# A change to a kernel

A Trainium2 kernel in raw Bass. Each change is traced through the code before it is run; then its result is given, and at the end why.

## The inputs

From the reference program:

~~~python
kernel_name = 'mk_flamingo_gated_d1_seqx_r4_e28f19'
~~~

The reference program's inputs, by name, type and shape:

~~~text
x: float32 [4, 512, 512]
itok_BxS_13_99985: int32 [4, 512]
ctx_2048: float32 [4, 512, 512]
g_xattn: float32 [1]
g_ffn: float32 [1]
L0_ffn_gate_w: float32 [512, 1536]
L0_ffn_up_w: float32 [512, 1536]
L0_ffn_down_w: float32 [1536, 512]
L0_ffn_gate_scale: float32 [1536]
L0_ffn_up_scale: float32 [1536]
L0_ffn_down_scale: float32 [512]
~~~

## The kernel

This version passes the check below. Parts that the changes do not touch are left out, as marked.

~~~python
from contextlib import ExitStack
import concourse.bass as bass
from concourse import mybir
F32, F16, BF16, I32 = mybir.dt.float32, mybir.dt.float16, mybir.dt.bfloat16, mybir.dt.int32
ALU = mybir.AluOpType
ACT = mybir.ActivationFunctionType
AX = mybir.AxisListType
RMAX = bass.bass_isa.ReduceOp.max
ds = bass.ds
P = 128
LN_EPS = 1e-5
VOCAB, EXPERTS = 25000, 4
PER_EXPERT = VOCAB // EXPERTS
# ... lines 14 to 17 left out
def build(nc, x, token_ids, ctx, g_xattn, g_ffn, gate_w, up_w, down_w, gate_scale, up_scale, down_scale, out):
    B, S, D = x.shape
    TOK = B * S
    TILES = TOK // P
    E = ctx.shape[0]
    KC = D // P
    INNER = gate_w.shape[1]
    IC = INNER // P
    STEPS = TILES + E - 1
    GROUPS = TOK // 512
    TPG = TILES // GROUPS
# ... lines 29 to 41 left out
    ctx_v = ctx.rearrange("e (r p) d -> e p r d", p=P)
# ... lines 43 to 45 left out
    with ExitStack() as stack:
        def sb(name, shape, dt):
            return stack.enter_context(nc.sbuf_tensor(name, shape, dt))
        def sem(name):
            return stack.enter_context(nc.semaphore(name))
        xs = sb("xs", [P, TILES, D], F32)
        Mh = sb("Mh", [P, E * KC * 512], F16)
        Ml = sb("Ml", [P, E * KC * 512], F16)
        X2 = sb("X2", [P, GROUPS, 2, KC, TPG, P], F16)
        W8 = sb("W8", [P, 3 * IC, 512], BF16)
        cs = sb("cs", [P, 2, KC, D], F32)
# ... lines 57 to 60 left out
        junk = sb("junk", [P, KC * D], BF16)
# ... lines 62 to 64 left out
        xTh = sb("xTh", [P, KC * P], F16)
        xTl = sb("xTl", [P, KC * P], F16)
# ... lines 67 to 70 left out
        sg = cs[:, 0, 0:2, :]
        fuse = cs[:, 0, 2:4, :]
        fh = cs[:, 1, 0:1, :].rearrange("p a n -> p (a n)").bitcast(F16).rearrange("p (b n) -> p b n", b=2)
        fl = cs[:, 1, 1:2, :].rearrange("p a n -> p (a n)").bitcast(F16).rearrange("p (b n) -> p b n", b=2)
        last_parts = w_sum[:].bitcast(F16).rearrange("p (b n) -> p b n", b=2)
        ident = sb("ident", [P, P], F32)
# ... lines 77 to 82 left out
        step128 = sb("step128", [P, STEPS], F32)
        step_pos = sb("step_pos", [P, STEPS], F32)
# ... lines 85 to 100 left out
        row_hot = sb("row_hot", [P, TILES, P], F16)
# ... lines 102 to 104 left out
        bound = sb("bound", [P, E - 1], F32)
        past = sb("past", [P, STEPS], F32)
        past2 = sb("past2", [P, STEPS], F32)
        e_of = sb("e_of", [P, STEPS], F32)
        pos = sb("pos", [P, STEPS], F32)
        cnt = sb("cnt", [P, STEPS], F32)
        cnt2 = sb("cnt2", [P, STEPS], F32)
        cnt3 = sb("cnt3", [P, STEPS], F32)
        mask = sb("mask", [P, STEPS], F32)
# ... lines 114 to 116 left out
        walk_f = sb("walk_f", [P, STEPS], F32)
# ... lines 118 to 123 left out
        gs_rows = sb("gs_rows", [IC, P], F32)
        us_rows = sb("us_rows", [IC, P], F32)
        gs = sb("gs", [P, IC], F32)
        us = sb("us", [P, IC], F32)
        dsc = sb("dsc", [P, D], F32)
# ... lines 129 to 133 left out
        m_scale = sb("m_scale", [P, E], F32)
# ... lines 135 to 139 left out
        stats = sb("stats", [P, 4, 2, 6], F32)
        mv = sb("mv", [P, 4, 2, 2], F32)
# ... lines 142 to 155 left out
        gate_mul = sb("gate_mul", [P, IC], F32)
        up_mul0 = sb("up_mul0", [P, IC], F32)
        up_mul = sb("up_mul", [P, IC], F32)
        bank = [stack.enter_context(nc.psum_tensor(f"bank{i}", [P, 512], F32)) for i in range(8)]
        Z, HT, XT, Y, X2T, SMALL = bank[0], bank[1], bank[2], bank[3], bank[4], bank[6]
        MT_SECOND = [bank[4], bank[3], bank[5], bank[7]]
        MT_NEXT = [bank[5], bank[7], bank[4]]
        MT_FIRST = [bank[5], bank[7], bank[0], bank[1]]
        ACC = [bank[0], bank[1], bank[2], bank[3]]
        GATE = [bank[5], bank[7]]
        UP = [bank[6], bank[4]]
        M_SUM = 192
# ... lines 168 to 174 stand in the diff
        counts_done = sem("counts_done")
        rank_read = sem("rank_read")
        place_done = sem("place_done")
        row_hot_done = sem("row_hot_done")
        tile_eq_done = sem("tile_eq_done")
        tile_tok_done = sem("tile_tok_done")
        order_mm = sem("order_mm")
        order_done = sem("order_done")
# ... lines 183 to 189 stand in the diff
        ssq_done = sem("ssq_done")
        msum_done = sem("msum_done")
        mchain = sem("mchain")
        mscale_done = sem("mscale_done")
        mT_done = sem("mT_done")
        mhi_done = sem("mhi_done")
        mlo_done = sem("mlo_done")
        stats_done = sem("stats_done")
        aggregated = sem("aggregated")
        mv_done = sem("mv_done")
        ln_chain = sem("ln_chain")
# ... lines 201 to 204 left out
        xhi_done = sem("xhi_done")
        xlo_done = sem("xlo_done")
# ... lines 207 to 231 left out
        fscale_done = sem("fscale_done")
        gate_done = sem("gate_done")
        up_done = sem("up_done")
        sg_done = sem("sg_done")
        fuse_done = sem("fuse_done")
        fh_done = sem("fh_done")
        fl_done = sem("fl_done")
        down_done = sem("down_done")
        acc_done = sem("acc_done")
        acc_free = sem("acc_free")
        added = sem("added")
# ... lines 243 to 248 stand in the diff
            return v.rearrange(pat).bitcast(F32)[:, t * D:(t + 1) * D]
        def x2_part(tile, part):
            if isinstance(tile, int):
                return X2[:, tile // TPG, part, :, tile % TPG, :]
            return X2[:, ds(tile >> 2, 1), part, :, ds(tile & 3, 1), :].rearrange("p a k b i -> p (a k b) i")
        def x2_group(g, part, k):
            if isinstance(g, int):
                return X2[:, g, part, k, :, :].rearrange("p t i -> p (t i)")
            return X2[:, ds(g, 1), part, k, :, :].rearrange("p g t i -> p (g t i)")
        def slab_slot(n):
            return n % 2 if first_slab(6) <= n < EARLY else n % 4
# ... lines 260 to 284 left out
        def fuse_part(g, c, part):
            return last_parts[:, part, :] if is_last_unit(g, c) else (fh, fl)[part][:, c % 2, :]
        def xs_tile(tile):
            if isinstance(tile, int):
                return xs[:, tile, :]
            return xs[:, ds(tile, 1), :].rearrange("p a d -> p (a d)")
        def ln_col(r, which, i):
            if isinstance(r, int):
                return ln_tab[:, r, which, i:i + 1]
            return ln_tab[:, ds(r, 1), which, i:i + 1].rearrange("p a i -> p (a i)")
        block = stack.enter_context(nc.Block())
# ... lines 296 to 308 stand in the diff
                for a in range(3):
                    for k in range(2 * KC):
                        if n == gu_slab(a, k):
                            src = (gate_v if k < KC else up_v)[:, k % KC, a * 512:(a + 1) * 512]
                for c in range(IC):
# ... lines 314 to 323 stand in the diff
        def _(pool):
            g = nc.gpsimd
            g.memset(zero[:], 0.0).then_inc(consts, 1)
            g.memset(ones[:], 1.0).then_inc(consts, 1)
            g.memset(ones32[:], 1.0).then_inc(consts, 1)
            g.memset(mhalf[:], -0.5).then_inc(consts, 1)
            g.memset(ln_half[:], -0.5).then_inc(consts, 1)
            g.memset(ones64[:], 1.0).then_inc(consts, 1)
            g.iota(iota_q[:], pattern=[[1, P]], base=0, channel_multiplier=0,
                   allow_small_or_imprecise_dtypes=True).then_inc(consts, 1)
            g.iota(tok_no[:], pattern=[[1, TILES]], base=0, channel_multiplier=TILES,
                   allow_small_or_imprecise_dtypes=True).then_inc(consts, 1)
            g.iota(step128[:], pattern=[[P, STEPS]], base=0, channel_multiplier=0,
                   allow_small_or_imprecise_dtypes=True).then_inc(consts, 1)
            g.iota(step_pos[:], pattern=[[P, STEPS]], base=0, channel_multiplier=1,
# ... lines 339 to 342 left out
            g.affine_select(out=ident[:], in_=zero[:], compare_op=ALU.not_equal, fill=1.0, base=0,
                            pattern=[[-1, P]], channel_multiplier=1).then_inc(consts, 1)
            g.affine_select(out=below[:], in_=ones[:], compare_op=ALU.is_gt, fill=0.0, base=0,
                            pattern=[[1, P]], channel_multiplier=-1).then_inc(consts, 1)
            pool.wait_ge(tile_eq_done, 1)
            g.tensor_tensor(tile_tok[:], tile_eq[:], tok_no[:].unsqueeze(2).to_broadcast([P, TILES, TILES]),
                            ALU.mult).then_inc(tile_tok_done, 1)
            pool.wait_ge(order_done, 1)
            def gather(t, done):
                g.indirect_dma_start(out=xs[:, t, :], out_offset=None, in_=x_rows[:],
                                     in_offset=bass.IndirectOffsetOnAxis(ap=order[:, t:t + 1], axis=0)
                                     ).then_inc(done, 16)
            def ln_scalars(r, slot, lo, hi):
                rr = slice(r, r + 1) if isinstance(r, int) else ds(r, 1)
# ... lines 357 to 360 left out
                g.tensor_tensor(ln_tab[:, rr, lo:hi, 1], prep[:, slot:slot + 1, lo:hi, 0], ln_tab[:, rr, lo:hi, 0],
                                ALU.mult).then_inc(ln_done, 1)
            def step_scalars(s, tile):
                g.tensor_tensor(step_ln[:, ds(s, 1), :], ln_tab[:, ds(tile, 1), 0, :],
                                mask[:, ds(s, 1)].unsqueeze(2).to_broadcast([P, 1, 2]),
                                ALU.mult).then_inc(step_ln_done, 1)
# ... lines 367 to 369 left out
            for t in range(3):
                gather(t, gathered[min(t, 1)])
            ln_scalars(0, 0, 0, 1)
            pool.wait_ge(ln_done, 1)
            pool.wait_ge(mask_done, 1)
            step_scalars(0, 0)
            gather(3, gathered[2])
# ... lines 377 to 380 left out
            for t in range(4, 7):
                gather(t, gathered[3])
# ... lines 383 to 385 left out
            for t in range(7, 10):
                gather(t, gathered[4])
# ... lines 388 to 390 left out
            for t in range(10, TILES):
                gather(t, gathered[5])
            def round_slab(n, slot):
# ... lines 394 to 396 left out
                g.tensor_tensor(w_sum[:], ws[:, slot], w_big[:, slot], ALU.add).then_inc(sum_done, 1)
                pool.wait_ge(sum_done, n + 1)
                dst = W8[:, n, :] if isinstance(n, int) else W8[:, ds(n, 1), :].rearrange("p a n -> p (a n)")
                g.tensor_tensor(dst, w_sum[:], w_big[:, slot], ALU.subtract).then_inc(q_done, 1)
            def ffn_norm(i, lo, hi):
# ... lines 402 to 404 left out
                g.tensor_scalar(f_top[:, lo:hi], b_inv[:, lo:hi], 2.0 ** 15 / 512, None,
                                ALU.mult).then_inc(binv_done, 1)
# ... lines 407 to 431 left out
            for t in range(TILES):
                if t < TILES - TPG:
                    pool.wait_ge(acc_free, TPG + t + 1)
                    g.tensor_tensor(xs[:, t, :], xs[:, t, :], slab_tile(t // TPG, t % TPG),
                                    ALU.add).then_inc(added, 1)
                    pool.wait_ge(added, t + 1)
                else:
                    pool.wait_ge(added_last, t - (TILES - TPG) + 1)
                g.indirect_dma_start(out=out_rows[:], out_offset=bass.IndirectOffsetOnAxis(
                    ap=order[:, t:t + 1], axis=0), in_=xs[:, t, :], in_offset=None).then_inc(stored, 16)
            pool.wait_ge(stored, 16 * TILES)
        @block.scalar
# ... lines 444 to 453 stand in the diff
                for k in chunks:
                    act.wait_ge(mT_done, KC * e + k + 1)
                    a.activation(Mh[:, (e * KC + k) * 512:(e * KC + k + 1) * 512], banks[k % len(banks)][:],
                                 ACT.Identity, scale=m_scale[:, e:e + 1]).then_inc(mhi_done, 1)
            def normalise(s, tile):
                act.wait_ge(step_ln_done, s + 1)
                if isinstance(s, int):
                    mul, add = step_ln[:, s, 0:1], step_ln[:, s, 1:2]
                else:
                    mul, add = (step_ln[:, ds(s, 1), i:i + 1].rearrange("p a i -> p (a i)") for i in range(2))
                a.activation(xn[:], xs_tile(tile), ACT.Identity, scale=mul, bias=add).then_inc(xn_done, 1)
            def x_high(s):
                act.wait_ge(xT_done, s + 1)
                a.activation(xTh[:], XT[:], ACT.Copy, scale=X_SCALE).then_inc(xhi_done, 1)
# ... lines 468 to 483 left out
            def slab_square(n, slot, count):
                act.wait_ge(q_done, n + 1)
                if not (isinstance(count, int) and count < 2):
                    act.wait_ge(norm_done, count - 1)
                w = W8[:, n, :] if isinstance(n, int) else W8[:, ds(n, 1), :].rearrange("p a n -> p (a n)")
                a.activation(sq[:, slot, :], w, ACT.Square).then_inc(sq_done, 1)
            def scale_down(c):
                act.wait_ge(fscale_done, 1 + c // (2 * KC))
                act.wait_ge(q_done, down_slab(c) + 1)
                w = W8[:, down_slab(c), :]
                a.activation(w, w, ACT.Copy, scale=f_inv[:, c:c + 1]).then_inc(scaled, 1)
            act.wait_ge(consts, 1)
            a.activation(warm[:], zero[:, 0:1], ACT.Silu)
# ... lines 497 to 510 stand in the diff
                code = a.value_load(walk[0:1, ds(s, 1)], min_val=0, max_val=4095)
                e = code & 3
                if prev:
                    act.wait_ge(hT_done, s)
                    if lo >= 2:
                        act.wait_ge(y_done, s - 1)
                    a.activation(hTh[:], HT[:], ACT.Copy).then_inc(hhi_done, 1)
                if nxt:
                    act.wait_ge(xT_done, s + 1)
                    if lo >= 2:
                        act.wait_ge(x1_done, s - 1)
                    if lo == 0:
                        act.wait_ge(gathered[1], 32)
# ... lines 524 to 530 left out
                if 1 <= lo < E - 1:
                    expert_high(lo + 1, range(KC - 1), MT_NEXT)
# ... lines 533 to 538 left out
                if 1 <= lo < E - 1:
                    expert_high(lo + 1, [KC - 1], MT_NEXT)
# ... lines 541 to 546 left out
                if lo == 0:
                    squares(3)
# ... lines 549 to 590 left out
            x2_high(TILES - 3, XT)
# ... lines 592 to 595 left out
            x2_high(TILES - 2, XT)
# ... lines 597 to 599 left out
            x2_high(TILES - 1, XT)
# ... lines 601 to 621 left out
        def _(dve):
            v = nc.vector
            chained = [0]
            def link(ins, s_, count):
                count[0] += 1
                ins.then_inc(s_, 1)
                dve.wait_ge(s_, count[0])
            mcount = [0]
            def expert_scale(e, between=None):
                c = slice(e, e + 1)
                dve.wait_ge(msum_done, e + 1)
                src = X2T[:, 0:1] if e == 0 else SMALL[:, M_SUM + e:M_SUM + e + 1]
                link(v.tensor_scalar(m_sum[:, c], src, 2.0 ** -40, 2.0 ** 80,
                                     ALU.max, ALU.min), mchain, mcount)
                link(v.tensor_scalar(half_exp[:, c], m_sum[:, c].bitcast(I32), 24, None,
                                     ALU.arith_shift_right), mchain, mcount)
                link(v.tensor_scalar(m_exp[:, c], half_exp[:, c], -1.0, float(127 + 77), ALU.mult, ALU.add),
# ... lines 639 to 641 left out
                link(v.tensor_scalar(m_scale[:, c].bitcast(I32), m_exp[:, c], 23, None,
                                     ALU.logical_shift_left), mchain, mcount)
                link(v.reciprocal(m_inv[:, c], m_scale[:, c]), mchain, mcount)
                v.tensor_scalar(z_scale[:, c], m_inv[:, c], 1.0 / X_SCALE, None, ALU.mult)
                v.tensor_scalar(h_scale[:, c], m_scale[:, c], 2.0 ** -24 / X_SCALE, None, ALU.mult)
                v.tensor_tensor(m_inv2[:, c], m_inv[:, c], m_inv[:, c], ALU.mult).then_inc(mscale_done, 1)
            def expert_y_scale(e):
                c = slice(e, e + 1)
                dve.wait_ge(mscale_done, e + 1)
                v.scalar_tensor_tensor(out=y_scale[:, c], in0=m_inv2[:, c], scalar=tgx24[:, 0:1], in1=m_inv[:, c],
                                       op0=ALU.mult, op1=ALU.mult)
            def prepare(slot, lo, hi):
                v.tensor_scalar(prep[:, slot, lo:hi, 0], mv[:, slot, lo:hi, 0], -1.0, None, ALU.mult)
                v.tensor_scalar(prep[:, slot, lo:hi, 1], mv[:, slot, lo:hi, 1], LN_EPS, None,
                                ALU.add).then_inc(mv_done, 1)
            dve.wait_ge(ids_in, 16)
            dve.wait_ge(consts, N_CONSTS)
            for j in range(1, E):
                ins = v.tensor_scalar(cge[:, j], ids[:], float((E - j) * PER_EXPERT), None, ALU.is_ge)
            link(ins, sort_v, chained)
            v.tensor_tensor(onehot[:], cge[:, 1:E + 1, :].rearrange("p e c -> p (e c)"),
                            cge[:, 0:E, :].rearrange("p e c -> p (e c)"), ALU.subtract).then_inc(onehot_done, 1)
            dve.wait_ge(counts_done, 1)
            total = SMALL[:, 64:128]
            link(v.tensor_tensor_scan(incl[:], ones64[:], total, 0.0, ALU.mult, ALU.add), sort_v, chained)
            link(v.tensor_tensor(base[:], incl[:], total, ALU.subtract), sort_v, chained)
            v.tensor_tensor(rank_e[:], SMALL[:, 0:64], base[:], ALU.add).then_inc(rank_read, 1)
            dve.wait_ge(rank_read, 1)
            link(v.tensor_tensor(rank_m[:], rank_e[:], onehot[:], ALU.mult), sort_v, chained)
            link(v.tensor_reduce(rank_f[:], rank_m[:].rearrange("p (e c) -> p c e", e=E), AX.X, ALU.add),
                 sort_v, chained)
            link(v.tensor_copy(rank_i[:], rank_f[:]), sort_v, chained)
            v.tensor_scalar(tile_i[:], rank_i[:], 7, None, ALU.arith_shift_right)
            link(v.tensor_scalar(row_i[:], rank_i[:], P - 1, None, ALU.bitwise_and), sort_v, chained)
            v.tensor_copy(row_f[:], row_i[:])
            v.tensor_copy(tile_f[:], tile_i[:]).then_inc(place_done, 1)
            dve.wait_ge(place_done, 1)
            v.tensor_tensor(tile_eq[:], iota_q[:, 0:TILES].unsqueeze(1).to_broadcast([P, TILES, TILES]),
                            tile_f[:].unsqueeze(2).to_broadcast([P, TILES, TILES]),
                            ALU.is_equal).then_inc(tile_eq_done, 1)
            for i in range(2):
                c = slice(i * TILES // 2, (i + 1) * TILES // 2)
                v.tensor_tensor(row_hot[:, c, :], iota_q[:].unsqueeze(1).to_broadcast([P, TILES // 2, P]),
                                row_f[:, c].unsqueeze(2).to_broadcast([P, TILES // 2, P]),
                                ALU.is_equal).then_inc(row_hot_done, 1)
            def copy_order():
# ... lines 688 to 693 stand in the diff
                                      ALU.min, ALU.add)
            link(ins, sort_v, chained)
# ... lines 696 to 710 stand in the diff
                                        op0=ALU.mult, op1=ALU.add), sort_v, chained)
            link(v.scalar_tensor_tensor(out=walk_f[:, :-1], in0=tile_of[:, 1:], scalar=16.0, in1=walk_f[:, :-1],
                                        op0=ALU.mult, op1=ALU.add), sort_v, chained)
            link(v.scalar_tensor_tensor(out=walk_f[:, 1:], in0=tile_of[:, :-1], scalar=256.0, in1=walk_f[:, 1:],
                                        op0=ALU.mult, op1=ALU.add), sort_v, chained)
# ... lines 716 to 744 stand in the diff
            def tile_stats(slot, which, tile):
                return v.bn_stats(stats[:, slot, which, :], xs_tile(tile))
            def aggregate(r, slot, lo, hi):
                dve.wait_ge(stats_done, r + 1)
                if not (isinstance(r, int) and r < STATS1_LEAD):
                    dve.wait_ge(ln_done, r - 1)
                dve.nop(nofuse=True)
                for i in range(lo, hi):
                    ins = v.bn_aggr(mv[:, slot, i, :], stats[:, slot, i, :])
                ins.then_inc(aggregated, 1)
                dve.wait_ge(aggregated, r + 1)
                dve.nop(nofuse=True)
                prepare(slot, lo, hi)
            def x_low(dst, src, high, ready, n):
                dve.wait_ge(ready, n)
                return v.scalar_tensor_tensor(out=dst, in0=src, scalar=X_SCALE, in1=high, op0=ALU.mult,
                                              op1=ALU.subtract)
            def x2_low(tile, src):
                return x_low(x2_part(tile, 1), src[:].rearrange("p (k i) -> p k i", k=KC), x2_part(tile, 0),
                             x2hi_done, tile + 1)
            def h_low(s, lo):
                dve.wait_ge(hhi_done, s + 1)
                if lo >= 1:
# ... lines 768 to 781 stand in the diff
                    dve.wait_ge(xn_done, xn_reads)
                row = xs_tile(tile)
                v.scalar_tensor_tensor(out=row, in0=Y[:], scalar=y_scale[:, ds(e, 1)], in1=row,
                                       op0=ALU.mult, op1=ALU.add).then_inc(x1_done, 1)
            fcount, nread = [0], [0]
            def ffn_norms(norms, a0, a1):
                if a0 == 0:
                    dve.wait_ge(scales_done, 1)
                    dve.wait_ge(norm_done, EARLY_NORMS)
                    v.tensor_copy(late_norms[:, 0:2 * KC], SMALL[:, 4 * KC * KC:4 * KC * KC + 2 * KC])
                for a in range(a0, a1):
                    src = norms[:, (a - a0) * 2 * KC * KC:(a - a0 + 1) * 2 * KC * KC]
                    ins = v.tensor_reduce(col_ssq[:, :, a * KC:(a + 1) * KC],
                                          src.rearrange("p (w k j) -> p w j k", w=2, k=KC), AX.X, ALU.add)
                link(ins, norms_read, nread)
                c = slice(a0 * KC, a1 * KC)
                v.tensor_tensor(nn[:, c], col_ssq[:, 0, c], col_ssq[:, 1, c], ALU.mult)
                link(v.tensor_tensor(gu[:, c], gs[:, c], us[:, c], ALU.mult), fchain, fcount)
                link(v.tensor_tensor(gu2[:, c], gu[:, c], gu[:, c], ALU.mult), fchain, fcount)
                link(v.tensor_tensor(b2[:, c], nn[:, c], gu2[:, c], ALU.mult), fchain, fcount)
                v.tensor_scalar(b2c[:, c], b2[:, c], 1e-30, 1e38, ALU.max, ALU.min).then_inc(b2_done, 1)
            def ffn_scales(i, a0, a1):
                c = slice(a0 * KC, a1 * KC)
                dve.wait_ge(binv_done, i + 1)
                link(v.tensor_scalar(f_scale[:, c].bitcast(I32), f_top[:, c].bitcast(I32), POW2_MASK, None,
                                     ALU.bitwise_and), fchain, fcount)
                v.tensor_scalar(gate_mul[:, c], gs[:, c], 1.0 / X_SCALE, None, ALU.mult)
                link(v.tensor_scalar(up_mul0[:, c], us[:, c], 1.0 / X_SCALE, None, ALU.mult), fchain, fcount)
                v.tensor_tensor(up_mul[:, c], up_mul0[:, c], f_scale[:, c], ALU.mult)
                v.reciprocal(f_inv[:, c], f_scale[:, c]).then_inc(fscale_done, 1)
            def round_stats(s, lo):
                if lo == 0:
                    dve.wait_ge(gathered[3], 48)
                if lo == 3:
                    dve.wait_ge(gathered[4], 48)
                if lo == 6:
                    dve.wait_ge(gathered[5], 96)
                first, last = (0 if lo + STATS1_LEAD < TILES else 1), (2 if lo >= STATS2_LAG else 1)
                slot = lo % 2
                if first == 0:
                    ins = tile_stats(slot, 0, s + STATS1_LEAD)
                if last == 2:
                    dve.wait_ge(x1_done, s - 1)
                    ins = tile_stats(slot, 1, s - STATS2_LAG)
                ins.then_inc(stats_done, 1)
                aggregate(s + STATS1_LEAD, slot, first, last)
            def product_h(s, lo, e):
                dve.wait_ge(silu_done, s + 1)
                if lo >= 1:
                    dve.wait_ge(hT_done, s)
                v.scalar_tensor_tensor(out=h[:], in0=Z[:], scalar=h_scale[:, ds(e, 1)], in1=silu_z[:],
                                       op0=ALU.mult, op1=ALU.mult).then_inc(h_done, 1)
            def first_step(code):
                expert_low(1, range(KC), MT_SECOND)
                tile_stats(2, 0, 2).then_inc(stats_done, 1)
# ... lines 837 to 842 stand in the diff
                tile_stats(3, 0, 3).then_inc(stats_done, 1)
                aggregate(3, 3, 0, 1)
                dve.wait_ge(tanh_done, 2)
                v.tensor_scalar(tgx24[:], tgx[:], 2.0 ** 24, None, ALU.mult).then_inc(gates_done, 1)
                dve.wait_ge(gates_done, 1)
                expert_y_scale(0)
                expert_y_scale(1)
            def step(s, lo, code):
                if lo == 0:
                    return first_step(code)
                prev, nxt = lo >= 1, lo < STEPS - 1
# ... lines 854 to 863 left out
                if lo + 1 < E:
                    expert_y_scale(lo + 1)
                    expert_low(lo + 1, range(KC - 1), MT_NEXT)
                product_h(s, lo, e)
                if nxt:
                    x_low(xTl[:], XT[:], xTh[:], xhi_done, s + 2).then_inc(xlo_done, 1)
                if lo + 1 < E:
                    expert_low(lo + 1, [KC - 1], MT_NEXT)
                if lo >= X2_LAG:
                    x2_low(s - X2_LAG, X2T).then_inc(x2lo_done, 1)
                if lo == STEPS - 1:
                    ffn_norms(SMALL, 0, 2)
                if prev:
                    add_expert(s - 1, e_prev, tile_prev, s + 2 if nxt else None)
                if lo + 2 < E:
                    expert_scale(lo + 2)
# ... lines 880 to 885 stand in the diff
                step(2 * half, lo, code)
                if lo < STEPS - 1:
                    step(2 * half + 1, lo + 1, code)
            for half in range(3):
                two_steps(half, 2 * half)
            with dve.Fori(3, 6) as half:
                two_steps(half, 6)
            two_steps(6, 12)
            with dve.Fori(7, 9) as half:
                two_steps(half, 14)
            two_steps(STEPS // 2, STEPS - 1)
# ... lines 897 to 899 left out
            tile_stats(1, 1, TILES - 2).then_inc(stats_done, 1)
# ... lines 901 to 909 left out
            def unit_fuse(g, c):
# ... lines 911 to 915 left out
                v.scalar_tensor_tensor(out=fuse[:, c % 2, :], in0=UP[c % 2][:], scalar=up_mul[:, c:c + 1],
                                       in1=sg[:, c % 2, :], op0=ALU.mult, op1=ALU.mult).then_inc(fuse_done, 1)
            def unit_low(g, c):
# ... lines 919 to 922 left out
                v.tensor_tensor(fuse_part(g, c, 1), fuse[:, c % 2, :], fuse_part(g, c, 0),
                                ALU.subtract).then_inc(fl_done, 1)
            x2_low(TILES - 3, XT).then_inc(x2lo_done, 1)
# ... lines 926 to 929 left out
            tile_stats(0, 1, TILES - 1).then_inc(stats_done, 1)
            aggregate(STEPS + STATS1_LEAD + 1, 0, 1, 2)
            unit_low(0, 0)
            x2_low(TILES - 2, XT).then_inc(x2lo_done, 1)
            unit_fuse(0, 1)
            x2_low(TILES - 1, XT).then_inc(acc_free, TPG)
            unit_low(0, 1)
            late_slabs(1)
            def group(g, first, last):
# ... lines 939 to 952 left out
                for t in range(TPG):
# ... lines 954 to 957 left out
                    v.tensor_tensor(slab_tile(g, t), ACC[t][:], dsb[:], ALU.mult).then_inc(acc_free, 1)
                    if last:
                        dve.wait_ge(acc_free, TPG + g * TPG + t + 1)
                        v.tensor_tensor(xs[:, g * TPG + t, :], xs[:, g * TPG + t, :], slab_tile(g, t),
                                        ALU.add).then_inc(added_last, 1)
# ... lines 963 to 968 left out
            group(GROUPS - 1, False, True)
        @block.tensor
        def _(pe):
            t_ = nc.tensor
            def transpose4(dst, src, done):
                for k in range(KC):
                    ins = t_.matmul(dst[:, k * P:(k + 1) * P], src[:, k * P:(k + 1) * P], ident[:],
                                    is_transpose=True, start=(k == 0), stop=(k == KC - 1))
                ins.then_inc(done, 1)
            pe.wait_ge(consts, N_CONSTS)
            pe.wait_ge(onehot_done, 1)
# ... lines 980 to 986 stand in the diff
                    if e == 1 and k >= 2:
                        pe.wait_ge(mlo_done, k - 1)
                    if e >= 2 and k == 0:
                        pe.wait_ge(mlo_done, KC * e)
# ... lines 991 to 1004 stand in the diff
                dst = X2T[:, 0:1] if e == 0 else SMALL[:, M_SUM + e:M_SUM + e + 1]
                t_.matmul(dst, ones32[:], part_ssq[:, e:e + 1], start=True,
                          stop=True).then_inc(msum_done, 1)
            expert_turn(0, range(KC - 1), MT_FIRST)
            expert_sum(0)
            pe.wait_ge(tile_tok_done, 1)
            pe.wait_ge(rank_read, 1)
            for c in range(TILES):
                if c % (TILES // 2) == 0:
                    pe.wait_ge(row_hot_done, c // (TILES // 2) + 1)
                ins = t_.matmul(SMALL[:, 128:128 + TILES], row_hot[:, c, :], tile_tok[:, c, :],
                                start=(c == 0), stop=(c == TILES - 1))
            ins.then_inc(order_mm, 1)
# ... lines 1018 to 1028 stand in the diff
            def product(dst, e, high, low, done):
                n = 0
                for k in range(KC):
                    mh = Mh[:, ds(e * (KC * 512) + k * 512, 512)]
                    ml = Ml[:, ds(e * (KC * 512) + k * 512, 512)]
                    for lhs, rhs in ((high, mh), (high, ml), (low, mh)):
                        ins = t_.matmul(dst[:], lhs[:, k * P:(k + 1) * P], rhs, start=(n == 0), stop=(n == 3 * KC - 1))
                        n += 1
                ins.then_inc(done, 1)
            def turn_h(s):
                pe.wait_ge(h_done, s + 1)
                transpose4(HT, h, hT_done)
# ... lines 1041 to 1050 left out
            def step(s, lo, code):
# ... lines 1052 to 1060 left out
                pe.wait_ge(xlo_done, s + 1)
                pe.wait_ge(mlo_done, KC * (min(lo, E - 1) + 1))
                product(Z, e, xTh, xTl, z_done)
                if lo < STEPS - 1:
                    pe.wait_ge(xn_done, s + 2)
                    transpose4(XT, xn, xT_done)
                if lo == 2:
                    expert_turn(lo + 1, [KC - 1], MT_NEXT)
                if lo >= X2_LAG:
                    turn_x2(s - X2_LAG, X2T)
                if lo >= 1:
                    product_y(s - 1, e_prev)
                if lo == 1:
# ... lines 1074 to 1079 stand in the diff
                pe.wait_ge(sq_done, count + 1)
                if isinstance(n, int) and n == 0:
                    pe.wait_ge(mscale_done, E)
                for j in range(KC):
                    out_col = dst[:, col + j:col + j + 1] if isinstance(col, int) else dst[:, ds(col + j, 1)]
                    ins = t_.matmul(out_col, sq[:, slot, j * P:(j + 1) * P], ones[:, 0:1], start=True, stop=True)
                ins.then_inc(norm_done, 1)
            def two_steps(half, lo):
                code = t_.value_load(walk[0:1, ds(2 * half, 1)], min_val=0, max_val=4095)
                step(2 * half, lo, code)
                if lo < STEPS - 1:
                    step(2 * half + 1, lo + 1, code)
# ... lines 1092 to 1103 left out
            def gate_up(g, c):
# ... lines 1105 to 1107 left out
                for dst, first, free, done in ((GATE, 0, sg_done, gate_done), (UP, KC, fuse_done, up_done)):
                    if not (isinstance(g, int) and g * IC + c < 2):
                        pe.wait_ge(free, g * IC + c - 1)
                    for k in range(KC):
                        w = W8[:, gu_slab(a, first + k), j * P:(j + 1) * P]
                        for part in range(2):
                            ins = t_.matmul(dst[c % 2][:], w, x2_group(g, part, k), start=(k == 0 and part == 0),
                                            stop=(k == KC - 1 and part == 1))
                    ins.then_inc(done, 1)
            def down_tile(g, c, t):
                for part in range(2):
                    ins = t_.matmul(ACC[t][:], fuse_part(g, c, part)[:, t * P:(t + 1) * P], W8[:, down_slab(c), :],
                                    start=(c == 0 and part == 0), stop=(c == IC - 1 and part == 1))
                return ins
            def down(g, c):
# ... lines 1123 to 1125 left out
                for t in range(TPG):
                    if c == 0:
                        pe.wait_ge(acc_free, g * TPG + t + 1)
                    ins = down_tile(g, c, t)
                    if c == IC - 1 and t < TPG - 1:
                        ins.then_inc(acc_done, 1)
                ins.then_inc(down_done, 1)
            code = t_.value_load(walk_last[0:1, 0:1], min_val=0, max_val=4095)
            pe.wait_ge(hlo_done, STEPS - 1)
            turn_h(STEPS - 1)
            pe.wait_ge(xlo_done, STEPS)
            turn_x2(TILES - 3, XT)
# ... lines 1138 to 1140 left out
            turn_x2(TILES - 2, XT)
            gate_up(0, 1)
            turn_x2(TILES - 1, XT)
# ... lines 1144 to 1172 left out
            for c in range(IC - 3, IC):
                ins = down_tile(g, c, TPG - 1)
            ins.then_inc(acc_done, 1)
# ... lines 1176 to 1191 left out
~~~

## The check

Each version is built for the chip and then run in the instruction-level simulator with its race detector on. The run must end, and the outputs must be finite and agree with the reference within bounds. A version can fail by a data race, a semaphore race, a deadlock, NaN or inf, wrong values, a read of memory that it has not written, or a refusal by the build. The simulator fills memory that was never written with NaN and refuses most reads of bytes that still belong to an earlier tile. The race detector takes semaphore waits and drains, with what follows from them, as order. Queue order serves between TensorE's matmuls and transposes, except in the row-tile case below; on another engine it does not order a compute instruction's write after an earlier compute instruction's read, whatever the distance. It also counts as data races, when nothing orders them, two engines on one PSUM bank and 32-partition quadrant, reads included; two matmuls from different row tiles of one tiling mode into one bank and quadrant; and two Pool instructions in which different Q7 cores both read or both write the same 16 partitions, the cores being counted from each operand's start partition. A wait on an engine's compute instruction covers its earlier compute instructions. Most reads of SBUF or PSUM bytes last written under another tensor's name are refused, padding included.

## Change 1, to the kernel above

~~~diff
--- before.py
+++ after.py
@@ -168,7 +168,8 @@
         consts = sem("consts")
         ids_in = sem("ids_in")
         params_in = sem("params_in")
-        ctx_in = [sem("ctx_in0"), sem("ctx_in1")]
+        dsc_in = sem("dsc_in")
+        ctx_in = [sem(f"ctx_in{e}") for e in range(E)]
         w_in = [sem(f"w_in{i}") for i in range(4)]
         sort_v = sem("sort_v")
         onehot_done = sem("onehot_done")
@@ -183,7 +184,6 @@
         gathered = [sem(f"gathered{i}") for i in range(6)]
         mask_done = sem("mask_done")
         walk_done = sem("walk_done")
-        scales_T = sem("scales_T")
         scales_done = sem("scales_done")
         tanh_done = sem("tanh_done")
         gates_done = sem("gates_done")
@@ -243,6 +243,10 @@
         added_last = sem("added_last")
         stored = sem("stored")
         N_CONSTS = 14
+        def expert_rows(e):
+            if e < 2:
+                return cs[:, e]
+            return X2[:, e].rearrange("p a k t i -> p (a k t i)").bitcast(F32).rearrange("p (r d) -> p r d", r=KC)
         def slab_tile(g, t):
             v = X2[:, g, :, :, :, :] if isinstance(g, int) else X2[:, ds(g, 1), :, :, :, :]
             pat = "p a k t i -> p (a k t i)" if isinstance(g, int) else "p g a k t i -> p (g a k t i)"
@@ -296,13 +300,12 @@
         @block.sync
         def _(sp):
             sp.dma_start(ids[:], ids_v).then_inc(ids_in, 16)
-            sp.dma_start(cs[:, 0], ctx_v[E - 1]).then_inc(ctx_in[0], 16)
-            sp.dma_start(cs[:, 1], ctx_v[E - 2]).then_inc(ctx_in[1], 16)
+            for e in range(E):
+                sp.dma_start(expert_rows(e), ctx_v[E - 1 - e]).then_inc(ctx_in[e], 16)
             sp.dma_start(gx[:], g_xattn.partition_broadcast(P)).then_inc(params_in, 16)
             sp.dma_start(gf[:], g_ffn.partition_broadcast(P)).then_inc(params_in, 16)
             sp.dma_start(gs_rows[:], gate_scale.rearrange("(c p) -> c p", p=P)).then_inc(params_in, 16)
             sp.dma_start(us_rows[:], up_scale.rearrange("(c p) -> c p", p=P)).then_inc(params_in, 16)
-            sp.dma_start(dsc[:], down_scale.partition_broadcast(P)).then_inc(params_in, 16)
             def load_slab(n):
                 if slab_before(n) is not None:
                     sp.wait_ge(sum_done, slab_before(n) + 1)
@@ -314,10 +317,8 @@
                     if n == down_slab(c):
                         src = down_v[:, c, :]
                 sp.dma_start(ws[:, slab_slot(n)], src).then_inc(w_in[slab_slot(n)], 16)
-            for e in range(2, E):
-                sp.wait_ge(mT_done, KC * (e - 1))
-                sp.wait_ge(ssq_done, e - 1)
-                sp.dma_start(cs[:, e % 2], ctx_v[E - 1 - e]).then_inc(ctx_in[e % 2], 16)
+            sp.wait_ge(gathered[1], 32)
+            sp.dma_start(dsc[:], down_scale.partition_broadcast(P)).then_inc(dsc_in, 16)
             for n in range(SLABS):
                 load_slab(n)
         @block.gpsimd
@@ -444,10 +445,10 @@
         def _(act):
             a = nc.scalar
             def squares(e):
-                act.wait_ge(ctx_in[e % 2], 16 * (e // 2 + 1))
+                act.wait_ge(ctx_in[e], 16)
                 if e:
                     act.wait_ge(ssq_done, e)
-                a.activation(junk[:], cs[:, e % 2].rearrange("p r d -> p (r d)"), ACT.Square,
+                a.activation(junk[:], expert_rows(e).rearrange("p r d -> p (r d)"), ACT.Square,
                              accum_out=part_ssq[:, e:e + 1]).then_inc(ssq_done, 1)
             def expert_high(e, chunks, banks):
                 act.wait_ge(mscale_done, e + 1)
@@ -497,14 +498,13 @@
             squares(0)
             squares(1)
             expert_high(0, range(KC), MT_FIRST)
-            act.wait_ge(params_in, 80)
+            act.wait_ge(params_in, 64)
             a.activation(tgx[:], gx[:], ACT.Tanh).then_inc(tanh_done, 1)
             a.activation(tgf[:], gf[:], ACT.Tanh).then_inc(tanh_done, 1)
+            squares(2)
             normalise(0, 0)
-            expert_high(1, range(2), MT_SECOND)
             x_high(0)
-            expert_high(1, range(2, KC), MT_SECOND)
-            squares(2)
+            expert_high(1, range(KC), MT_SECOND)
             act.wait_ge(walk_done, 1)
             def step(s, lo):
                 prev, nxt = lo >= 1, lo < STEPS - 1
@@ -688,6 +688,16 @@
                 dve.wait_ge(order_mm, 1)
                 v.tensor_copy(order[:], SMALL[:, 128:128 + TILES]).then_inc(order_done, 1)
             expert_scale(0, copy_order)
+            def expert_low(e, chunks, banks):
+                dve.wait_ge(mscale_done, e + 1)
+                for k in chunks:
+                    w = slice((e * KC + k) * 512, (e * KC + k + 1) * 512)
+                    dve.wait_ge(mhi_done, KC * e + k + 1)
+                    v.scalar_tensor_tensor(out=Ml[:, w], in0=banks[k % len(banks)][:], scalar=m_scale[:, e:e + 1],
+                                           in1=Mh[:, w], op0=ALU.mult, op1=ALU.subtract).then_inc(mlo_done, 1)
+            def step_no(ins):
+                ins.then_inc(sort_v, 1)
+                chained[0] += 1
             starts = [base[:, e * TILES:e * TILES + 1] for e in range(1, E)]
             for e in range(1, E):
                 ins = v.tensor_scalar(bound[:, e - 1:e], starts[e - 1], float(TOK - 1), float(P * e - P),
@@ -696,15 +706,32 @@
             link(v.tensor_scalar(past[:], step128[:], bound[:, 0:1], None, ALU.is_gt), sort_v, chained)
             link(v.scalar_tensor_tensor(out=past2[:], in0=step128[:], scalar=bound[:, 1:2], in1=past[:],
                                         op0=ALU.is_gt, op1=ALU.add), sort_v, chained)
-            link(v.scalar_tensor_tensor(out=e_of[:], in0=step128[:], scalar=bound[:, 2:3], in1=past2[:],
-                                        op0=ALU.is_gt, op1=ALU.add), sort_v, chained)
-            v.scalar_tensor_tensor(out=pos[:], in0=e_of[:], scalar=-float(P), in1=step_pos[:],
-                                   op0=ALU.mult, op1=ALU.add).then_inc(sort_v, 1)
-            chained[0] += 1
+            step_no(v.scalar_tensor_tensor(out=e_of[:], in0=step128[:], scalar=bound[:, 2:3], in1=past2[:],
+                                           op0=ALU.is_gt, op1=ALU.add))
+            expert_low(0, [0], MT_FIRST)
             dve.wait_ge(sort_v, chained[0])
-            v.tensor_scalar(cnt[:], pos[:], starts[0], None, ALU.is_ge).then_inc(sort_v, 1)
-            chained[0] += 1
-            v.tensor_copy(walk_f[:], e_of[:])
+            step_no(v.scalar_tensor_tensor(out=pos[:], in0=e_of[:], scalar=-float(P), in1=step_pos[:],
+                                           op0=ALU.mult, op1=ALU.add))
+            expert_low(0, [1], MT_FIRST)
+            dve.wait_ge(sort_v, chained[0])
+            step_no(v.tensor_scalar(cnt[:], pos[:], starts[0], None, ALU.is_ge))
+            expert_low(0, [2], MT_FIRST)
+            dve.wait_ge(sort_v, chained[0])
+            step_no(v.scalar_tensor_tensor(out=cnt2[:], in0=pos[:], scalar=starts[1], in1=cnt[:],
+                                           op0=ALU.is_ge, op1=ALU.add))
+            expert_low(0, [3], MT_FIRST)
+            dve.wait_ge(sort_v, chained[0])
+            step_no(v.scalar_tensor_tensor(out=cnt3[:], in0=pos[:], scalar=starts[2], in1=cnt2[:],
+                                           op0=ALU.is_ge, op1=ALU.add))
+            dve.wait_ge(gathered[0], 16)
+            v.bn_stats(stats[:, 0, 0, :], xs[:, 0, :]).then_inc(stats_done, 1)
+            dve.wait_ge(sort_v, chained[0])
+            v.tensor_tensor(mask[:], cnt3[:], e_of[:], ALU.is_equal).then_inc(mask_done, 1)
+            dve.wait_ge(stats_done, 1)
+            v.bn_aggr(mv[:, 0, 0, :], stats[:, 0, 0, :]).then_inc(aggregated, 1)
+            step_no(v.tensor_copy(walk_f[:], e_of[:]))
+            dve.wait_ge(aggregated, 1)
+            prepare(0, 0, 1)
             link(v.scalar_tensor_tensor(out=tile_of[:], in0=step128[:], scalar=1.0 / P, in1=e_of[:],
                                         op0=ALU.mult, op1=ALU.subtract), sort_v, chained)
             link(v.scalar_tensor_tensor(out=walk_f[:, 1:], in0=e_of[:, :-1], scalar=4.0, in1=walk_f[:, 1:],
@@ -716,29 +743,6 @@
             v.tensor_scalar(last_f[:], tile_of[:, STEPS - 1:STEPS], 64.0, e_of[:, STEPS - 1:STEPS], ALU.mult, ALU.add)
             link(v.tensor_copy(walk[:], walk_f[:]), sort_v, chained)
             v.tensor_scalar(walk_last[:], last_f[:], 4.0, None, ALU.mult).then_inc(walk_done, 1)
-            dve.wait_ge(gathered[0], 16)
-            v.bn_stats(stats[:, 0, 0, :], xs[:, 0, :]).then_inc(stats_done, 1)
-            dve.wait_ge(sort_v, chained[0])
-            v.scalar_tensor_tensor(out=cnt2[:], in0=pos[:], scalar=starts[1], in1=cnt[:],
-                                   op0=ALU.is_ge, op1=ALU.add).then_inc(sort_v, 1)
-            chained[0] += 1
-            dve.wait_ge(stats_done, 1)
-            v.bn_aggr(mv[:, 0, 0, :], stats[:, 0, 0, :]).then_inc(aggregated, 1)
-            dve.wait_ge(sort_v, chained[0])
-            v.scalar_tensor_tensor(out=cnt3[:], in0=pos[:], scalar=starts[2], in1=cnt2[:],
-                                   op0=ALU.is_ge, op1=ALU.add).then_inc(sort_v, 1)
-            chained[0] += 1
-            dve.wait_ge(aggregated, 1)
-            prepare(0, 0, 1)
-            dve.wait_ge(sort_v, chained[0])
-            v.tensor_tensor(mask[:], cnt3[:], e_of[:], ALU.is_equal).then_inc(mask_done, 1)
-            def expert_low(e, chunks, banks):
-                dve.wait_ge(mscale_done, e + 1)
-                for k in chunks:
-                    w = slice((e * KC + k) * 512, (e * KC + k + 1) * 512)
-                    dve.wait_ge(mhi_done, KC * e + k + 1)
-                    v.scalar_tensor_tensor(out=Ml[:, w], in0=banks[k % len(banks)][:], scalar=m_scale[:, e:e + 1],
-                                           in1=Mh[:, w], op0=ALU.mult, op1=ALU.subtract).then_inc(mlo_done, 1)
             def slab_big(n, slot):
                 dve.wait_ge(abs_done, n + 1)
                 v.tensor_scalar(w_big[:, slot], w_big[:, slot], FP8_FLOOR, None, ALU.max).then_inc(big_done, 1)
@@ -768,14 +772,10 @@
                     dve.wait_ge(y_done, s)
                 v.tensor_tensor(hTl[:], HT[:], hTh[:], ALU.subtract).then_inc(hlo_done, 1)
             expert_scale(1)
-            expert_low(0, range(KC), MT_FIRST)
-            dve.wait_ge(scales_T, 1)
-            v.tensor_copy(gs[:], SMALL[:, 160:160 + IC])
-            v.tensor_copy(us[:], SMALL[:, 176:176 + IC]).then_inc(scales_done, 1)
+            x_low(xTl[:], XT[:], xTh[:], xhi_done, 1).then_inc(xlo_done, 1)
             dve.wait_ge(gathered[1], 32)
             tile_stats(1, 0, 1).then_inc(stats_done, 1)
             aggregate(1, 1, 0, 1)
-            x_low(xTl[:], XT[:], xTh[:], xhi_done, 1).then_inc(xlo_done, 1)
             def add_expert(s, e, tile, xn_reads):
                 dve.wait_ge(y_done, s + 1)
                 if xn_reads is not None:
@@ -837,6 +837,9 @@
                 aggregate(2, 2, 0, 1)
                 product_h(0, 0, code & 3)
                 x_low(xTl[:], XT[:], xTh[:], xhi_done, 2).then_inc(xlo_done, 1)
+                dve.wait_ge(msum_done, 3)
+                v.tensor_copy(gs[:], SMALL[:, 160:160 + IC])
+                v.tensor_copy(us[:], SMALL[:, 176:176 + IC]).then_inc(scales_done, 1)
                 h_low(0, 0)
                 expert_scale(2)
                 dve.wait_ge(gathered[2], 16)
@@ -880,6 +883,7 @@
                 if lo == 2:
                     round_stats(1, 1)
                 if lo == 4:
+                    dve.wait_ge(dsc_in, 16)
                     v.tensor_scalar(dsb[:], dsc[:], tgf[:, 0:1], None, ALU.mult).then_inc(gates_done, 1)
             def two_steps(half, lo):
                 code = v.value_load(walk[0:1, ds(2 * half, 1)], min_val=0, max_val=4095)
@@ -980,7 +984,7 @@
             t_.matmul(SMALL[:, 0:64], below[:], onehot[:], start=True, stop=True)
             t_.matmul(SMALL[:, 64:128], ones[:], onehot[:], start=True, stop=True).then_inc(counts_done, 1)
             def expert_turn(e, chunks, banks):
-                pe.wait_ge(ctx_in[e % 2], 16 * (e // 2 + 1))
+                pe.wait_ge(ctx_in[e], 16)
                 for k in chunks:
                     if e == 1 and k == 0:
                         pe.wait_ge(mscale_done, 1)
@@ -991,14 +995,14 @@
                     if e >= 2 and k == KC - 1:
                         pe.wait_ge(mlo_done, KC * e + 1)
                     for r in range(KC):
-                        ins = t_.matmul(banks[k % len(banks)][:, r * P:(r + 1) * P], cs[:, e % 2, r, k * P:(k + 1) * P],
+                        ins = t_.matmul(banks[k % len(banks)][:, r * P:(r + 1) * P], expert_rows(e)[:, r, k * P:(k + 1) * P],
                                         ident[:], is_transpose=True, start=(r == 0), stop=(r == KC - 1))
                     ins.then_inc(mT_done, 1)
             def expert_sum(e):
                 pe.wait_ge(ssq_done, e + 1)
                 if e == 1:
                     pe.wait_ge(order_done, 1)
-                if e == 2:
+                if e == 3:
                     pe.wait_ge(scales_done, 1)
                 if e >= 1:
                     pe.wait_ge(mscale_done, e)
@@ -1018,11 +1022,9 @@
             expert_turn(0, [KC - 1], MT_FIRST)
             expert_sum(1)
             expert_turn(1, range(KC), MT_SECOND)
-            pe.wait_ge(params_in, 80)
-            pe.wait_ge(mscale_done, 2)
-            t_.matmul(SMALL[:, 160:160 + IC], gs_rows[:], ident[0:IC, 0:IC], is_transpose=True, start=True, stop=True)
-            t_.matmul(SMALL[:, 176:176 + IC], us_rows[:], ident[0:IC, 0:IC], is_transpose=True, start=True,
-                      stop=True).then_inc(scales_T, 1)
+            for i in range(10):
+                t_.matmul(XT[:], row_hot[:, 0, :], row_hot[:, 0:KC, :].rearrange("p c i -> p (c i)"),
+                          start=True, stop=True)
             pe.wait_ge(xn_done, 1)
             transpose4(XT, xn, xT_done)
             pe.wait_ge(walk_done, 1)
@@ -1074,6 +1076,13 @@
                     expert_turn(lo + 1, [KC - 1], MT_NEXT)
                 for i, n in enumerate(squared_of(s, lo)):
                     norms(n, n, (max(first_slab(lo) - 2, 0) + i) % 2, SMALL, KC * n)
+                if lo == 0:
+                    pe.wait_ge(params_in, 64)
+                    pe.wait_ge(mscale_done, 2)
+                    t_.matmul(SMALL[:, 160:160 + IC], gs_rows[:], ident[0:IC, 0:IC], is_transpose=True, start=True,
+                              stop=True)
+                    t_.matmul(SMALL[:, 176:176 + IC], us_rows[:], ident[0:IC, 0:IC], is_transpose=True, start=True,
+                              stop=True)
                 if lo + 2 < E:
                     expert_sum(lo + 2)
             def norms(n, count, slot, dst, col):
~~~

### Trace

1. Hunks in order.
- Semaphores: `dsc_in` is new, `ctx_in` becomes one per expert, `scales_T` goes.
- `expert_rows(e)`: `cs[:, e]` for e<2, else `X2[:, e]` viewed as F32.
- SP: four context loads up front, `dsc` loaded later behind `gathered[1]`, the wait loop for e=2,3 removed.
- ACT: `squares` uses `expert_rows`; `params_in` 80 becomes 64; `squares(2)` moves before `normalise(0, 0)`; `expert_high(1)` runs whole after `x_high(0)`.
- DVE: `expert_low(0)` is interleaved with the step-table chain; the mask and first statistics come before `walk_f`; the first `x_low` comes before tile 1's statistics; `gs`/`us` copies move into `first_step`; `dsb` waits `dsc_in`.
- PE: `expert_rows` as operand, `scales_done` wait moves from e=2 to e=3, ten matmuls into XT (bank 2), scale transposes into SMALL (bank 6) move to the end of step 0.

2. Sizes. `two_steps(STEPS // 2, STEPS - 1)` follows halves 7 and 8, so STEPS=19 and, with E=4, TILES=16. The shape of `x`, [4, 512, 512], gives D=512, KC=4, GROUPS=4, TPG=4. `X2[:, e]` holds 2·4·4·128 = 4096 F16 = 8192 bytes per partition; an expert needs 4·512·4 = 8192 bytes. The view fits exactly, and the tensor name stays X2, so the name rule is satisfied. `slab_tile` uses a similar contiguous flatten and F32 bitcast. The semaphore total grows by two.

3. Can an X2 write hit experts 2 or 3 while they are in use? They occupy groups 2 and 3. `x2_part` puts tile t in group t//4, so group 2 is first written at tile 8, in a step at or after 8. Expert 3's turn ends at lo=2 (`if lo == 2: expert_turn(lo + 1, [KC - 1]...)`). `turn_x2` for tile 8 is later on PE, and its completion covers PE's earlier reads. ACT's own read in `squares(3)` is a write-after-read on ACT, which queue order does not settle. PE's `expert_sum(3)` waits `ssq_done` 4 before that turn, so the transpose that `x2_high` consumes carries the order, provided its omitted body waits for the transpose it reads. DVE's `x2_low` waits `x2hi_done`. The context DMAs have no earlier writer to meet. The `cs` aliases `sg`, `fuse`, `fh`, `fl` are written only in the FFN part, after the same turns.

4. Semaphore counts on SP. `params_in` now gets gx, gf, gs_rows, us_rows: 4·16 = 64, equal to both new waits, so all four loads are required to be complete. Each `ctx_in[e]` gets one 16. `gathered[min(t, 1)]` gives 16 to index 0 and 32 to index 1, so SP's wait for 32 is met only by both gathers. Those depend on `order_done`, which needs only ids, context 0 and constants. No cycle through SP. `dsc` is read under `dsc_in` 16; `tgf` was covered by `tanh_done` 2 in `first_step`.

5. DVE chain. `e_of` is counted by `step_no`; `pos` follows `dve.wait_ge(sort_v, chained[0])`. The same wait stands before `cnt`, `cnt2`, `cnt3` and before `mask`. `walk_f` is copied with `step_no`, and the `link` on `tile_of` waits for a count that includes it before `walk_f[:, 1:]` is updated. All `sort_v` increments come from DVE, in order. `bn_aggr` waits `stats_done` 1 and `prepare` waits `aggregated` 1. Closed.

6. Does interleaved `expert_low(0)` deadlock? Chunk k needs `mhi_done` k+1. ACT runs squares 0, squares 1, `expert_high(0)`, needing `mscale_done` 1 and `mT_done` up to 4. The fourth turn is on PE behind the order matmuls, which need `tile_tok_done`, `rank_read` and `row_hot_done` 2. DVE issued their inputs before this point, and Pool's product needs only `tile_eq_done`. `copy_order` needs `order_mm`, issued before that fourth turn. DVE reads each of banks 5, 7, 0, 1 after ACT has finished it.

7. PE's `expert_turn(1)` writes banks 4, 3, 5, 7. Bank 4 waits `mscale_done` 1, after DVE read the sum in X2T. Chunk 2 waits `mlo_done` 1 and chunk 3 waits `mlo_done` 2, the last readers of banks 5 and 7. Bank 3 has no earlier reader.

8. ACT's new order: `x_high(0)` needs `xT_done` 1. PE reaches that after `expert_turn(1)`, the ten matmuls and `xn_done` 1. `normalise(0, 0)` precedes `x_high(0)` on ACT; it needs Pool's `step_ln`, hence `mask_done` and `mv_done`, both issued by DVE before it waits for `xhi_done`. Nothing in that loop needs `expert_high(1)`. Then DVE's moved `x_low` needs only `xhi_done` 1. `expert_high(1)` needs `mscale_done` 2, issued by DVE's `expert_scale(1)` ahead of `x_low`, and `mT_done` 8. DVE takes `expert_low(1)` in `first_step`. `junk` is safe in `squares(2)` because of `ssq_done` 2.

9. The ten matmuls. `row_hot[:, 0, :]` is [128,128] F16, the moving side is [128,512] F16, output one bank. PE already waited `row_hot_done` 2. Bank 2 belongs to neither MT_FIRST nor MT_SECOND, and nobody reads it before `xT_done`. The following transposes rewrite all 512 columns in PE order with start on k=0, so no residue stays. DVE's XT read ends before the next XT transpose through `xlo_done` 1.

10. Step 0 product and banks: Z (bank 0) and HT (bank 1) were MT_FIRST; PE waits `mlo_done` 4. Y (bank 3) was MT_SECOND; step 1 waits `mlo_done` 8 before `product_y(0)`. `expert_turn(2)` waits `mlo_done` 8 as well.

11. Scale transposes. PE waits `params_in` 64 and `mscale_done` 2, so DVE has finished SMALL's column 193. They write 160.. and 176.., then `expert_sum(2)` writes column 194 with start=True. Does that start destroy the scales? The Trainium skill's PSUM page says only the written bits are cleared, not data, so they stay readable. No accumulation spans the clear.

12. Does DVE collide with PE on bank 6? DVE waits `msum_done` 3, whose matmul is after both transposes, then copies `gs`, `us` and reads column 194. The next PE writes there are `expert_sum(3)`, after `scales_done` 1 and `mscale_done` 3, and `norms`, whose first call waits `mscale_done` E=4. Both come after the copies. The transposes have IC rows at partition 0 and the sum has 128 rows. Are these different row tiles of one mode? Both start at row 0, and a narrower tile would be another mode than the full array; the stated bank rule does not cover that pair. Their columns are disjoint.

13. Does `msum_done` 3 before `h_low(0, 0)` block? PE's end of step 0 needs `xlo_done` 1, `xn_done` 2, `ssq_done` 3, all supplied without `h_low`. The printed `first_step` puts `x_low` for 2 before the wait. `ssq_done` 3 now comes early from ACT. Lines 1052 to 1060 are left out, but the previous code's `expert_sum(2)` stood at the same place. Closed by `turn_h` needing only `h_done`, which `product_h` already gave.

14. Removed waits. `scales_T` had one waiter and one increment, both removed. `ffn_norms` still has `scales_done`. SP's `mT_done`/`ssq_done` waits guarded `cs` reuse, which no longer occurs.

15. No fault is found. The riskiest access is the context data in X2 groups 2 and 3, closed by tile 8 being the first tile there and by PE's `ssq_done` waits ahead of its transpose. Next is the bank 6 sequence, closed by `msum_done` 3 and `scales_done`. The remaining doubt is in left-out lines and the unequal row counts on bank 6. The forecast is a pass.

Verdict before the run: it passes the check (chance of passing: 86 in 100).

### Result

The version passed the check. It also gave the right result on a Trainium2 chip.

## Why change 1 passed

A near version failed with a data race:

~~~text
PsumBankConflict: PSUM bank conflict (core 0): DVE READ(bank6) and the earlier PE WRITE(bank6) both use PSUM bank 6, partitions 0-31, and nothing orders them: the earlier instruction is PE instruction #85 and engine DVE is only synchronized with PE instructions through #84.
Prior Instruction I-3937 :  PE Matmult wait:S[mscale_done]>=2 out=[dt.float32@bank6_set+194:[[512, 128], [1, 1]]] in=[dt.float32@part_ssq_set+2:[[4, 128], [1, 1]], dt.float32@ones32_set:[[128, 128], [1, 128]]] start_tensor_calc=True stop_tensor_calc=True tile_size=(128, 128) tile_position=(0, 0)  update:S[msum_done]++1
[cut]
~~~

From that version to this one:

~~~diff
--- before.py
+++ after.py
@@ -185,5 +185,4 @@
         mask_done = sem("mask_done")
         walk_done = sem("walk_done")
-        scales_T = sem("scales_T")
         scales_done = sem("scales_done")
         tanh_done = sem("tanh_done")
@@ -839,5 +838,5 @@
                 product_h(0, 0, code & 3)
                 x_low(xTl[:], XT[:], xTh[:], xhi_done, 2).then_inc(xlo_done, 1)
-                dve.wait_ge(scales_T, 1)
+                dve.wait_ge(msum_done, 3)
                 v.tensor_copy(gs[:], SMALL[:, 160:160 + IC])
                 v.tensor_copy(us[:], SMALL[:, 176:176 + IC]).then_inc(scales_done, 1)
@@ -1084,5 +1083,5 @@
                               stop=True)
                     t_.matmul(SMALL[:, 176:176 + IC], us_rows[:], ident[0:IC, 0:IC], is_transpose=True, start=True,
-                              stop=True).then_inc(scales_T, 1)
+                              stop=True)
                 if lo + 2 < E:
                     expert_sum(lo + 2)
~~~

The place most easily broken is bank 6 in `first_step`. At the end of step 0, PE transposes the scales into columns 160 and 176 of `SMALL`, then `expert_sum(2)` at once writes column 194 of the same bank. It waits for `ssq_done` 3 and `mscale_done` 2, neither of which follows DVE's copies of `gs` and `us`; its `scales_done` wait now applies only to `e == 3`.

The line that keeps it right is `dve.wait_ge(msum_done, 3)`. That increment belongs to the sum's matmul, and a wait on an engine's compute instruction covers its earlier compute instructions, so both transposes and the sum are complete before DVE reads. The next writers of bank 6, `expert_sum(3)` and the first `norms`, wait for `scales_done` 1 and `mscale_done` 4.

The near version had `dve.wait_ge(scales_T, 1)`, incremented by the `us` transpose. DVE was therefore ordered only through PE #84, while #85, I-3937, wrote `bank6_set+194` with `update:S[msum_done]++1`. The DVE reader is not named; it is likely the `gs` or `us` copy. The columns are disjoint, but the deciding rule counts bank and 32-partition quadrant. It is in the check's text, in the message and on the Trainium skill's PSUM page.

The trace in hindsight. The forecast was right. Step 12 decided it: it names `msum_done` 3, says its matmul is after both transposes, and finds the later writers behind `scales_done` 1 and `mscale_done` 4. Step 13 rests partly on left-out lines of PE's step and on where the previous code had `expert_sum(2)`; step 3 rests on the omitted body of `x2_high`. The pass settles both for the simulator. It also settles there step 12's doubt about IC-row transposes beside the 128-row sum; the message shows `tile_size=(128, 128)` for the sum alone.

To carry over. When matmuls that fill a PSUM bank move directly before another PE write to that bank, check that the reader's wait covers the last write, not just the one that made its data. Check too that the next writer waits for the reader, even where the columns are disjoint.
